# A change to a kernel

A Trainium2 kernel in raw Bass. Each change is traced through the code before it is run; then its result is given, and at the end why.

## The inputs

From the reference program:

~~~python
kernel_name = 'mk_adaln_d1_jaxref_r4_47b42b'
~~~

The reference program's inputs, by name, type and shape:

~~~text
L0_attn_input_: float32 [4, 512, 512]
L0_attn_in_proj_w: float32 [3136, 512]
L0_attn_conv1d_weight: float32 [2048, 1, 4]
L0_attn_conv1d_bias: float32 [2048]
L0_attn_z_bias: float32 [1024]
L0_attn_D: float32 [64]
L0_attn_out_proj_w: float32 [512, 1024]
L0_ffn_weight: float32 [512, 512]
L0_ffn_bias: float32 [512]
L0_c: float32 [4, 512]
L0_wmod: float32 [512, 3072]
~~~

## The kernel

This version passes the check below. Parts that the changes do not touch are left out, as marked.

~~~python
from contextlib import ExitStack
import concourse.bass as bass
from concourse import mybir
F32 = mybir.dt.float32
# ... lines 5 to 10 stand in the diff
HD = DI // NH
HG = NH // NG
KC = D // P
Q = 64
NC = L // Q
GP = NG // 2
U_TOK = 2 * Q
UPS = L // U_TOK
STEPS = GP * NB
NU = STEPS * UPS
NT = 6
KS = 4
# ... lines 23 to 27 left out
R_NEG, R_POS, R_ALL = 64, 80, 84
# ... lines 29 to 40 left out
def wait(eng, sem, count):
    if not isinstance(count, int) or count > 0:
        eng.wait_ge(sem, count)
class Shared:
    pass
def overlaid(nc, ctx, name, shape):
    with nc.sbuf_tensor(name, shape, F32R) as early:
        pass
    late = ctx.enter_context(nc.sbuf_tensor(name + "_place", shape, F32))
    return early, late
def adaln_kernel(nc, x, w_in, conv_w, conv_b, z_bias, d_skip, w_out, w_ffn, b_ffn, cond, w_mod, out):
    with ExitStack() as ctx:
        s = Shared()
        def sb(name, shape, dt=F32):
            return ctx.enter_context(nc.sbuf_tensor(name, shape, dt))
# ... lines 56 to 58 left out
        s.A, s.DB, s.XT, s.GB = (s.bank[4], s.bank[5], s.bank[0]), s.bank[1], s.bank[2], s.bank[3]
        s.ident = sb("ident", [P, P])
        s.mod_t = sb("mod_t", [P, 4, KC, NB])
        s.h_hi = sb("h_hi", [P, NB, KC, L], F32R)
        s.h_lo, h_place = overlaid(nc, ctx, "h_lo", [P, NB, KC, L])
# ... lines 64 to 77 left out
        s.ga, s.bias, s.alpha = late[:, 0:4, :, :].rearrange("p b k n -> p b (k n)"), *(
            late[:, 4 + i, :, :].rearrange("p k n -> p (k n)") for i in range(2))
# ... lines 80 to 83 left out
        s.wend = sb("wend", [P, GP, NB, UPS, 2 * HG])
# ... lines 85 to 89 left out
        with nc.Block() as block:
            @block.sync
            def _(sp):
# ... lines 93 to 95 left out
            def _(pe):
# ... lines 97 to 99 left out
            def _(act):
# ... lines 101 to 103 left out
            def _(dve):
# ... lines 105 to 107 left out
            def _(pool):
# ... lines 109 to 111 left out
    def sb(name, shape, dt=F32):
        return ctx.enter_context(nc.sbuf_tensor("t_" + name, shape, dt))
    def sem(name):
        return ctx.enter_context(nc.semaphore("t_" + name))
# ... lines 116 to 134 left out
def first_part(nc, s, outer, x, w_in, conv_w, conv_b, z_bias, d_skip, cond, w_mod):
    def sem(name):
        return outer.enter_context(nc.semaphore("p_" + name))
# ... lines 138 to 143 stand in the diff
    gs, ga = kept("gs", [P, 2, NB, KC]), kept("ga", [P, 2, NB, KC])
    with ExitStack() as ctx:
        def sb(name, shape, dt=F32):
            return ctx.enter_context(nc.sbuf_tensor("p_" + name, shape, dt))
        c4, th4, row = sb("c4", [NB, D]), sb("th4", [NB, D]), sb("row", [P, 2, D])
        wa_raw, xn2, _ = sb("wa_raw", [NH, D]), sb("xn2", [P, 2, D]), sb("pad5", [P, 4, D])
        wraw, wst = sb("wraw", [P, 2, D]), sb("wst", [P, 2, 2 * P])
        stage, hf = sb("stage", [R_ALL, 2 * HG * Q]), sb("hf", [P, 2, L])
        wm = sb("wm", [P, KC, 2 * D])
        xt, xn = sb("xt", [P, 4, D]), sb("xn", [P, 2, D])
        lstage, _ = sb("lstage", [R_ALL, 2 * U_TOK]), sb("pad2", [P, P])
        wa_hi, wa_lo, _ = sb("wa_hi", [P, KC, 3 * NH], F32R), sb("wa_lo", [P, KC, 3 * NH], F32R), sb("pad3", [P, 2, P])
        hf2 = sb("hf2", [P, 2, L])
# ... lines 157 to 163 stand in the diff
    zero_sc = sem("zero_sc")
    gate_abs, gate_v, gate_pe, gate_ready = sem("gate_abs"), sem("gate_v"), sem("gate_pe"), sem("gate_ready")
    ln_bn, ln_st, ln_eps, ln_rs, ln_n = sem("ln_bn"), sem("ln_st"), sem("ln_eps"), sem("ln_rs"), sem("ln_n")
    t_pe, h_act = sem("t_pe"), sem("h_act")
    h_lo = [sem("h_lo_pool"), sem("h_lo_dve")]
    wa_pe, wa_act, wa_dve, gpc_half = sem("wa_pe"), sem("wa_act"), sem("wa_dve"), sem("gpc_half")
    wt_pe, w_act, w_pool = sem("wt_pe"), sem("w_act"), sem("w_pool")
    a_pe, we_pe, we_ev = sem("a_pe"), sem("we_pe"), sem("we_ev")
    a_exp, a_act, a_v = ([sem(f"{n}{i}") for i in range(2)] for n in ("a_exp", "a_act", "a_v"))
    N_SMALL = 10 + 2
    A_DT, A_SUM, A_END, A_LO = 13, 14, 15, 16
    B_HI, B_EA, B_CD, B_WE = 1, 2, 3, 4
# ... lines 176 to 183 stand in the diff
    LOW_ON_DVE = (5, 7)
    ROOTS = ((0, 4), (4, 6), (6, 8), (8, 12), (12, 16))
    MOD, DTB = s.bank[6], s.bank[7]
# ... lines 187 to 192 left out
    def lows(n):
        own = sum(m in LOW_ON_DVE for m in range(n + 1))
        return n + 1 - own, own
    def wait_low(eng, n):
        on_pool, on_dve = lows(n)
        wait(eng, h_lo[0], on_pool)
        wait(eng, h_lo[1], on_dve)
# ... lines 200 to 206 left out
    MODA = MOD[:, P:3 * P]
# ... lines 208 to 215 left out
    def sync(sp):
# ... lines 217 to 227 left out
        def load_weights(t):
            if t >= 2:
                sp.wait_ge(wt_pe, 2 * (t - 2) + 2)
            first = tile_rows(0, W_TILE[t])
# ... lines 232 to 270 left out
    def store_decays(sp, pb):
        rows2 = slice(pb * P, pb * P + P)
        hi, sums, ea = (s.chain[:, pb, i, :] for i in (2, 3, 4))
# ... lines 274 to 290 left out
    def gpsimd(pool):
# ... lines 292 to 298 left out
        def constant_shapes():
# ... lines 300 to 318 left out
            pool.affine_select(out=even, in_=even, compare_op=ALU.is_ge, fill=0.0,
                               base=17, pattern=[[0, 2], [0, Q]], channel_multiplier=-1).then_inc(konst, 1)
            pool.wait_ge(konst, 8)
            pool.affine_select(out=odd, in_=odd, compare_op=ALU.is_ge, fill=0.0,
                               base=-18, pattern=[[0, 2], [0, Q]], channel_multiplier=1).then_inc(konst, 1)
        def chunk_starts():
            cmv = chunk_on[:, :].rearrange("p (c q) -> p c q", q=Q)
            pool.wait_ge(konst, 9)
            pool.affine_select(out=cmv, in_=cmv, compare_op=ALU.not_equal, fill=0.0,
                               base=0, pattern=[[0, NC], [1, Q]], channel_multiplier=0).then_inc(konst, 1)
        def low_part(n):
            b, k = n // KC, n % KC
            pool.wait_ge(h_act, n + 1)
            pool.tensor_tensor(s.h_lo[:, b, k, :], hf_of(n), s.h_hi[:, b, k, :].bitcast(F32),
                               ALU.subtract).then_inc(h_lo[0], 1)
        def roots(n):
            a, b = ROOTS[n]
            pool.wait_ge(ln_st, b)
            pool.tensor_scalar(rstd[:, a:b, 0:1], mv[:, a:b, 1:2], EPS, None, ALU.add).then_inc(ln_eps, 1)
# ... lines 338 to 340 left out
        def weights(n):
            t, w = W_TILE[n // 2], slice(2 * (n % 2), 2 * (n % 2) + 2)
            pool.wait_ge(w_act, n + 1)
            pool.tensor_tensor(s.w_lo[:, t, w, :], wst[:, n % 2, :].rearrange("p (k r) -> p k r", k=2),
                               s.w_hi[:, t, w, :].bitcast(F32), ALU.subtract).then_inc(w_pool, 1)
        constant_shapes()
        pool.wait_ge(konst, 9)
# ... lines 348 to 361 left out
        for n in range(8, 12):
            weights(n)
# ... lines 364 to 371 stand in the diff
        dve.wait_ge(ln_bn, i + 1)
        dve.bn_aggr(mv[:, i, :], st[:, i, :]).then_inc(ln_st, 1)
    def vector(dve, convolve, silu):
# ... lines 375 to 382 left out
        dve.scalar_tensor_tensor(out=c4[:, :], in0=th4[:, :], scalar=1.0, in1=c4[:, :],
                                 op0=ALU.add, op1=ALU.mult).then_inc(cond_step, 1)
        dve.wait_ge(cond_step, 3)
        dve.wait_ge(zero_sc, 1)
        dve.tensor_scalar(scT[:, :, 0:NB], MOD[:, 0:KC * NB].rearrange("p (k b) -> p k b", k=KC),
                          0.5, None, ALU.mult).then_inc(cond_step, 1)
        def modulation(n):
            dve.wait_ge(mod_pe, 1)
            dve.tensor_scalar(s.mod_t[:, n, :, :].rearrange("p (j i) b -> p j i b", j=2), early_columns((CA, SA)[n]),
                              1.0 - n % 2, None, ALU.add).then_inc(mod_ready, 1)
        def normalize(i):
            dve.wait_ge(ln_rs, rooted(i))
            if i >= 4:
                dve.wait_ge(t_pe, i - 3)
            dve.tensor_scalar(xn_of(i), x_of(i), mv[:, i, 0:1], rstd[:, i, 1:2],
                              ALU.subtract, ALU.mult).then_inc(ln_n, 1)
        def low_part(n):
            b, k = n // KC, n % KC
            dve.wait_ge(h_act, n + 1)
            dve.tensor_tensor(s.h_lo[:, b, k, :], hf_of(n), s.h_hi[:, b, k, :].bitcast(F32),
                              ALU.subtract).then_inc(h_lo[1], 1)
        for i in range(4):
# ... lines 405 to 410 stand in the diff
                          wa_hi[:, :, 64:128].bitcast(F32), ALU.subtract).then_inc(wa_dve, 1)
        for i in range(4, 7):
# ... lines 413 to 431 left out
        dve.tensor_scalar(s.gpc[:, :, :], s.gpc[:, :, :], 0.5, None, ALU.mult).then_inc(gpc_half, 1)
# ... lines 433 to 498 left out
    def decays(act, pb):
        end, hi, pl, ea = (s.chain[:, pb, i, :] for i in (1, 2, 3, 4))
# ... lines 501 to 517 left out
    def scalar(act, linear, tanh):
        act.wait_ge(d_c, 16)
        act.activation(th4[:, :], c4[:, :], ACT.Tanh, scale=0.5).then_inc(cond_step, 1)
        def make_h(n):
# ... lines 522 to 524 left out
            scale, bias = s.mod_t[:, 0, k, b:b + 1], s.mod_t[:, 1, k, b:b + 1]
# ... lines 526 to 593 left out
    def turn_rows(pe, late):
        pe.wait_ge(sec_cp, 1 + late)
        dst = MOD if late else MODA
# ... lines 597 to 599 left out
    def dt_inputs(pe, pb, q):
# ... lines 601 to 603 left out
        first = 64 - 64 * q
# ... lines 605 to 731 left out
def tile_order():
# ... lines 733 to 738 left out
    for p, (n, t) in enumerate(places):
        if n >= STEPS:
            continue
        for part in range(2):
            half = 2 * p + part
# ... lines 744 to 748 left out
TILES, PART_AT, TILE_END = tile_order()
TILE_NO = {nt: k for k, nt in enumerate(TILES)}
# ... lines 751 to 773 left out
def main_part(nc, s, outer, start, x, w_in, w_out, w_ffn, b_ffn):
    with ExitStack() as ctx:
        def sb(name, shape, dt=F32):
            return ctx.enter_context(nc.sbuf_tensor("m_" + name, shape, dt))
        def sem(name):
            return outer.enter_context(nc.semaphore("m_" + name))
        m_ = Shared()
        xs, Bt = sb("xs", [P, 2, 2, L]), sb("Bt", [P, 2, L])
        Ct, cv = sb("Ct", [P, 2, L]), sb("cv", [P, 3, L])
# ... lines 783 to 796 stand in the diff
        dd_ready = sem("dd_ready")
        in_done, lin_done, tap_done, conv_done, tanh_done, silu_done = (
# ... lines 799 to 807 stand in the diff
        NP = NWP + NWO + NWF
        m_.in_done, m_.silu_done, m_.exp_done, m_.m_done, m_.yd_done, m_.xt_done, m_.t1_done = (
            in_done, silu_done, exp_done, m_done, yd_done, xt_done, t1_done)
        m_.g_done, m_.yo_done, m_.y_out, m_.y_stored, m_.w_lo_done, m_.w_copied, m_.d_done = (
            g_done, yo_done, y_out, y_stored, w_lo_done, w_copied, d_done)
        def tok(u):
            return slice((u % UPS) * U_TOK, (u % UPS + 1) * U_TOK)
        def chunk(u, c):
            first = (u % UPS) * U_TOK + c * Q
            return slice(first, first + Q)
# ... lines 818 to 821 left out
        def rows_of(i):
            r = (i - NWP) // 2 % 4
            return slice(r * P, (r + 1) * P)
        def high_of(i):
            half = slice(2 * (i % 2), 2 * (i % 2) + 2)
            if i < NWP:
                return s.w_hi[:, W_ORDER[i % 12 // 2], half, :]
            return s.h_hi[:, (i - NWP) // 8, half, rows_of(i)]
        def low_of(i):
            half = slice(2 * (i % 2), 2 * (i % 2) + 2)
            if i < NWP:
                return s.w_lo[:, W_ORDER[i % 12 // 2], half, :]
# ... lines 834 to 839 stand in the diff
            ea_v = s.ea_d.rearrange("(b g q h) t -> b g q h t", b=NB, g=GP, q=2)
            dd_v = s.dd_d.rearrange("(b g q h) t -> b g q h t", b=NB, g=GP, q=2)
# ... lines 842 to 846 left out
            def load_decays(u):
                gp, b = u // (NB * UPS), u // UPS % NB
                for c in range(2):
                    first = R_POS + 2 * c
                    sp.dma_start(s.R[first:first + 2, u % 2, :, :].bitcast(F32).rearrange("r q (h s) -> r (q h) s", s=Q),
                                 a_v[:, b, gp, :, chunk(u, c)]).then_inc(rl_ready[u % 2], 16)
                for r in range(2):
                    first = R_NEG + HG * r
                    sp.dma_start(s.Lm[first:first + HG, u % 2, :, :].bitcast(F32),
                                 na_v[r, b, gp, :, :, tok(u)]).then_inc(rl_ready[u % 2], 16)
            def load_scales(n):
                for q in range(2):
                    for_heads = ea_v[n % NB, n // NB, q].unsqueeze(1).broadcast_to([HG, HD, L])
                    sp.dma_start(ea[:, n % 2, q, :], for_heads).then_inc(ea_ready[n % 2], 16)
            def load_skips(n):
                wait(sp, t1_done, 2 * n)
# ... lines 863 to 865 left out
            def load_weights(gp, i):
                t = W_ORDER[i]
                src = w_x[gp, t] if t < 2 else w_bc[t - 2, gp] if t < 4 else w_z[gp, t - 4]
# ... lines 869 to 872 left out
                sp.dma_start(wraw[:, i % 2, :], src).then_inc(wraw_ready[i % 2], 16)
            def load_last_weights(j):
                r, hh = j % 4, j // 4
                if j == 0:
                    sp.wait_ge(start.we_ev, 2 * UPS)
                if hh < 2:
                    src = w_out[r * P:(r + 1) * P, hh * D:(hh + 1) * D]
                else:
                    src = w_ffn[r * P:(r + 1) * P, :]
# ... lines 882 to 899 left out
            for v in range(-2, NU):
# ... lines 901 to 936 left out
                if v == 61:
# ... lines 938 to 941 left out
                    sp.dma_start(s.bias, b_ffn.rearrange("(o n) -> o n", o=1).broadcast_to([P, D])).then_inc(s.d_bias, 16)
            sp.wait_ge(d_done, 2 * NU)
# ... lines 944 to 947 left out
        def store_last(sp):
            y_v = s.y_d.rearrange("(g q p) t -> g p q t", q=2, p=P)
            sp.wait_ge(y_out, 2 * STEPS)
            sp.dma_start(y_v[GP - 1][:, :, (NB - 1) * L:NB * L], t1[:, :, :]).then_inc(y_stored, 16)
        def tensor(pe, tail):
            def project(k, part):
                n, t = TILES[k]
                if part == 0:
                    if n % NB == 0 and n >= NB:
                        pe.wait_ge(w_lo_done, (n // NB - 1) * 12 + 2 * W_ORDER.index(t) + 2)
                    if n < NB:
                        pe.wait_ge(start.w_pool, start.weights_ready(t))
# ... lines 960 to 963 left out
                    wait(pe, silu_done, k - 2)
                for m in range(6 * part, 6 * part + 6):
                    kc, w, h = m // 3, (s.w_hi, s.w_hi, s.w_lo)[m % 3], (s.h_hi, s.h_lo, s.h_hi)[m % 3]
# ... lines 967 to 969 left out
            def decay(u, q):
                if q == 0:
                    pe.wait_ge(rl_ready[u % 2], 64 * (u // 2 + 1))
                wait(pe, exp_done, 2 * u + q)
                pe.matmul(DB[:, :], s.Lm[:, u % 2, q, :], s.R[:, u % 2, q, :], start=True, stop=True).then_inc(d_done, 1)
            def turn_x(u):
                n = u // UPS
                if u % UPS == 0:
                    pe.wait_ge(silu_done, TILE_NO[n, 1] + 1)
                wait(pe, xp_done, u)
                for q in range(2):
                    ins = pe.transpose(XT[:, q * P:(q + 1) * P], xs[:, n % 2, q, tok(u)], s.ident[:, :])
                ins.then_inc(xt_done, 1)
            def turn_b(u):
                n = u // UPS
# ... lines 985 to 1002 stand in the diff
                pe.wait_ge(xw_done, u + 1)
                pe.wait_ge(bt_read, u + 1)
# ... lines 1005 to 1036 stand in the diff
                if half == 0:
                    if i < NWP:
                        pe.wait_ge(wraw_ready[raw % 2], 16 * (raw // 2 + 1))
# ... lines 1040 to 1043 left out
                wait(pe, w_copied, i)
                for k in range(2):
                    ins = pe.transpose(XT[:, k * P:(k + 1) * P], src[:, (2 * half + k) * P:(2 * half + k + 1) * P], s.ident[:, :])
                ins.then_inc(w_pe, 1)
            def alpha():
                pe.wait_ge(ones_ready, 1)
# ... lines 1050 to 1055 stand in the diff
                u = v + 2
                for sl in range(4):
                    slot = 4 * v + sl
                    if (v, sl) == (-2, 2):
                        start.turn_sections(pe)
                    if (v, sl) == (-1, 0):
# ... lines 1062 to 1074 stand in the diff
                        decay(u, 1)
                        turn_b(u)
                    if slot + 8 in PART_AT:
                        project(*PART_AT[slot + 8])
                    if sl == 1 and u < NU:
                        if slot >= 1 and piece_at(slot - 1) is not None:
                            pe.wait_ge(w_copied, piece_at(slot - 1) + 1)
                        if v in (-2, 5):
                            pe.wait_ge(start.we_ev, UPS if v < 0 else 2 * UPS)
# ... lines 1084 to 1093 stand in the diff
                    if (v, sl) == (NU - 1, 1):
                        alpha()
        def scalar(act, tail):
            def linear(k):
# ... lines 1098 to 1100 left out
                wait(act, silu_done, k - 2)
                scale, bias = (s.gpc[:, gp, o + KS - 1:o + KS], s.gpc[:, gp, o + KS:o + KS + 1]) if t < 4 else (0.5, s.gpc[:, gp, 16 + t:17 + t])
                act.activation(cv[:, k % 3, :], A[k % 3][:, :], ACT.Identity, scale=scale, bias=bias).then_inc(lin_done, 1)
# ... lines 1104 to 1109 left out
            def exponent(u, q):
                act.wait_ge(d_done, 2 * u + q + 1)
                wait(act, yd_done, u - 1)
                act.activation(M[:, u % 2, q, :], DB[:, :], ACT.Exp).then_inc(exp_done, 1)
            def spread(u):
# ... lines 1115 to 1126 stand in the diff
                act.wait_ge(w_pe, i + 1)
                if i >= NWP + NWO:
                    act.wait_ge(in_done, TILE_NO[LAST - 1, 4] + 1)
                    act.activation(s.sign[:, 2 * half:2 * half + 2, rows_of(i)], turned, ACT.Copy, scale=2.0, bias=-1.0).then_inc(w_copied, 1)
                    return
                wait(act, w_lo_done, i - 1)
                if i < 2:
                    act.wait_ge(start.w_pool, 2 * NT)
                act.activation(high_of(i), turned, ACT.Copy)
                act.activation(wst[:, half, :], XT[:, 0:256], ACT.Copy).then_inc(w_copied, 1)
            def magnitudes(r):
                act.wait_ge(s.raw_ready[NWO // 2 + r], 16)
# ... lines 1139 to 1145 stand in the diff
                    slot = 4 * v + sl
                    if (v, sl) == (-2, 2):
                        start.gate_sizes(act)
                    if (v, sl) == (-1, 0):
                        start.gate_rows(act)
                    if slot >= 1 and piece_at(slot - 1) is not None:
                        weights(piece_at(slot - 1))
                    if (v, sl) == (2, 1):
# ... lines 1154 to 1159 stand in the diff
                        exponent(u, 0)
                        spread(u)
                    if sl == 3 and u < NU:
# ... lines 1163 to 1166 left out
                    if sl == 3 and v in SIGN_AT:
                        magnitudes(SIGN_AT[v])
                    if (v, sl) in ((60, 0), (61, 0)):
# ... lines 1170 to 1172 left out
            act.activation(s.alpha, XT[:, :], ACT.Copy).then_inc(s.al_done, 1)
        def vector(dve, tail):
            def convolve(k):
# ... lines 1176 to 1178 left out
                for tap in range(KS - 2, -1, -1):
# ... lines 1180 to 1182 left out
                    ins = dve.scalar_tensor_tensor(out=cv[:, k % 3, lag:], in0=A[k % 3][:, 0:L - lag],
                                                   scalar=s.gpc[:, gp, o:o + 1], in1=cv[:, k % 3, lag:],
                                                   op0=ALU.mult, op1=ALU.add)
                    ins.then_inc(conv_done if tap == 0 else tap_done, 1)
            def silu(k):
                n, t = TILES[k]
                dve.wait_ge(tanh_done, k + 1)
                if t < 2 and n >= 2:
                    dve.wait_ge(xt_done, UPS * (n - 1))
                    dve.wait_ge(t1_done, 2 * n - 2)
                if t == 2 and n >= 2:
                    dve.wait_ge(g_done, UPS * (n - 1))
                if t == 3 and n >= 2:
                    dve.wait_ge(yo_done, UPS * (n - 1))
                if t >= 4:
                    wait(dve, y_out, 2 * n)
                    dve.wait_ge(start.a_pe, 2)
                dst = (xs[:, n % 2, 0, :], xs[:, n % 2, 1, :], Bt[:, n % 2, :], Ct[:, n % 2, :], gate[:, 0, :], gate[:, 1, :])[t]
                dve.scalar_tensor_tensor(out=dst, in0=A[k % 3][:, :], scalar=1.0, in1=cv[:, k % 3, :],
                                         op0=ALU.add, op1=ALU.mult).then_inc(silu_done, 1)
            def mix(u, q):
# ... lines 1204 to 1235 stand in the diff
                dve.wait_ge(s_part, n * (NC - 2) + w)
                dve.tensor_tensor(S[:, m % 4, :], S1[:, c, :], added, ALU.add).then_inc(s_new, 1)
            def signs(r):
# ... lines 1239 to 1241 left out
                dve.tensor_scalar(s.wdiag[:, r, :], s.ident[:, :], s.wsum[:, r:r + 1], 1.0 / D, ALU.mult, ALU.mult).then_inc(s.w_diag, 1)
            start.vector(dve, convolve, silu)
            for v in range(-2, NU):
                for sl in range(4):
                    slot = 4 * v + sl
                    if (v, sl) == (-2, 2):
                        start.mlp_columns(dve)
                    if (v, sl) == (-2, 3):
                        start.gate_values(dve)
                    if (v, sl) == (-1, 1):
                        start.skips(dve, 0)
                    if sl == 1 and 0 <= v + 1 < NU:
# ... lines 1254 to 1264 left out
                    if (v, sl) == (-1, 3):
                        start.softplus(dve, 1)
                    if (v, sl) == (0, 3):
                        start.finish_times(dve, 1)
                    if (v, sl) == (1, 3):
                        start.sums(dve, 1)
                    if (v, sl) == (2, 3):
                        start.low_sums(dve, 1)
                    if (v, sl) == (4, 3):
                        start.skips(dve, 1)
                    if sl == 3 and v - 1 in SIGN_AT:
                        signs(SIGN_AT[v - 1])
                    if (v, sl) == (NU - 1, 0):
# ... lines 1278 to 1285 stand in the diff
        def gpsimd(pool, tail):
            def weigh(u):
                n, i = u // UPS, u % UPS
                pool.wait_ge(xp_done, u + 1)
                wait(pool, st_done, u)
# ... lines 1291 to 1299 stand in the diff
                if w == 0 or w == NC - 1:
                    return
                pool.wait_ge(cd_ready[b // 2], 32)
                pool.wait_ge(s_new, n * (NC - 1) + w)
                pool.tensor_tensor(S1[:, c, :].rearrange("p (h d) -> p h d", h=HG),
                                   S[:, (m - 1) % 4, :].rearrange("p (h d) -> p h d", h=HG),
                                   cd[:, b // 2, gp, :, b % 2 * NC + w].unsqueeze(2).broadcast_to([P, HG, HD]), ALU.mult).then_inc(s_part, 1)
            def skip(n, q):
                if q == 0:
                    pool.wait_ge(silu_done, TILE_NO[n, 1] + 1)
                    pool.wait_ge(dd_ready, 32 * (n + 1))
                    wait(pool, y_stored, 16 * n)
# ... lines 1312 to 1321 stand in the diff
                pool.wait_ge(t2_done, 2 * n + q + 1)
                pool.tensor_tensor(t1[:, q, :], t1[:, q, :], gate[:, q, :], ALU.mult).then_inc(y_out, 1)
# ... lines 1324 to 1330 left out
            start.gpsimd(pool)
            for v in range(-2, NU):
# ... lines 1333 to 1338 stand in the diff
                for sl in range(2):
                    slot = 4 * v + sl
                    if slot >= 1 and piece_at(slot - 1) is not None:
                        split(piece_at(slot - 1))
                if v >= 4 and m == 0:
                    gate_out(done, 0)
                if v + 2 < NU:
                    weigh(v + 2)
                    fade(v + 2, 0)
                if v >= 4 and m == 0:
                    gate_out(done, 1)
                if v > 0 and i == (2 if n == 0 else 1):
# ... lines 1351 to 1357 stand in the diff
                    tail.low_y(pool, Step(0, v - 60))
        m_.store_last, m_.close = store_last, close
        m_.sync, m_.tensor, m_.scalar, m_.vector, m_.gpsimd = sync, tensor, scalar, vector, gpsimd
        return m_
def load_tail_y(nc, s, sp, b, t):
    y_v = s.y_d.rearrange("(k p) (b t n) -> b t p k n", p=P, b=NB, t=L // P)
    sp.dma_start(s.yt[t].rearrange("p a (k n) -> p (a k) n", n=P), y_v[b, t]).then_inc(s.d_y[t], 16)
def load_gate(s, sp, g, b):
    sp.dma_start((s.ga, s.gb)[g][:, b, :], s.g_d[g, b:b + 1, :].broadcast_to([P, D])).then_inc((s.d_ga, s.d_gb)[g][b], 16)
# ... lines 1367 to 1369 left out
def tail_part(nc, s, ctx, main, x, out):
    def sb(name, shape, dt=F32):
        return ctx.enter_context(nc.sbuf_tensor("t_" + name, shape, dt))
    def sem(name):
        return ctx.enter_context(nc.semaphore("t_" + name))
    KI, TT = DI // P, L // P
    hf, h_hi = sb("hf", [P, 2, KC, P]), sb("h_hi", [P, 2, KC, P], F32R)
    h_lo = sb("h_lo", [P, 2, KC, P], F32R)
    f1, o, small = sb("f1", [P, 2, D]), sb("o", [P, 2, D]), sb("small", [P, D])
    xn, _ = sb("xn", [P, 2, D]), sb("rest", [P, D])
    st_, mv, rstd = (small[:, a:a + 2 * n].rearrange("p (i n) -> p i n", i=2) for a, n in ((0, 6), (12, 2), (16, 3)))
    half, down = small[:, 22:23], small[:, 23:25]
# ... lines 1382 to 1386 left out
    konst, gb_read, scaled = sem("konst"), sem("gb_read"), sem("scaled")
    yhi_done, ylo_done, op_done = sem("yhi_done"), sem("ylo_done"), sem("op_done")
    gated, x2_done, bn_done, st_done, eps_done, pw_done, rs_done, xn_done = (
        sem(n) for n in ("gated", "x2_done", "bn_done", "st_done", "eps_done", "pw_done", "rs_done", "xn_done"))
    tr_done, hf_done, hhi_done, hlo_done, ffn_done, f1_done, res_done, o_done = (
        sem(n) for n in ("tr_done", "hf_done", "hhi_done", "hlo_done", "ffn_done", "f1_done", "res_done", "o_done"))
# ... lines 1393 to 1397 left out
    FIRST, LAST = Step(0, 0), Step(NB - 1, TT - 1)
# ... lines 1399 to 1435 left out
    def scalar(act):
        def normalize(st):
# ... lines 1438 to 1441 left out
            act.activation(rstd[:, st.b % 2, 2:3], down[:, st.b % 2:st.b % 2 + 1], ACT.Copy,
                           scale=rstd[:, st.b % 2, 1:2]).then_inc(rs_done, 1)
            act.wait_ge(rs_done, st.n(1, 1))
            act.activation(xn[:, st.b % 2, :], x2[:, st.b, :], ACT.Identity, scale=rstd[:, st.b % 2, 1:2],
                           bias=rstd[:, st.b % 2, 2:3]).then_inc(xn_done, 1)
        def modulated(st, k, dst):
            return act.activation(dst[:, st.b % 2, k, :], TB[st.b % 2][:, k * P:(k + 1) * P], ACT.Identity,
                                  scale=s.mod_t[:, 2, k, st.gp].unsqueeze(1), bias=s.mod_t[:, 3, k, st.gp].unsqueeze(1))
# ... lines 1450 to 1583 left out
    def total(eng, st):
# ... lines 1585 to 1663 left out
~~~

## The check

Each version is built for the chip and then run in the instruction-level simulator with its race detector on. The run must end, and the outputs must be finite and agree with the reference within bounds. A version can fail by a data race, a semaphore race, a deadlock, NaN or inf, wrong values, a read of memory that it has not written, or a refusal by the build. The simulator fills memory that was never written with NaN and refuses most reads of bytes that still belong to an earlier tile.

## Change 1, to the kernel above

~~~diff
--- before.py
+++ after.py
@@ -5,6 +5,7 @@
 F32R = mybir.dt.float32r
 ALU = mybir.AluOpType
 ACT = mybir.ActivationFunctionType
+AX = mybir.AxisListType
 P = 128
 NB, L, D = 4, 512, 512
 DI, NG, NS, NH = 1024, 8, 64, 64
@@ -138,6 +139,7 @@
     def kept(name, shape):
         return outer.enter_context(nc.sbuf_tensor("p_" + name, shape, F32))
     chunk_on = kept("chunk_on", [P, L])
+    s.own_half = kept("own_half", [P, 2])
     scT, st, mv, rstd = kept("scT", [P, KC, 32]), kept("st", [P, 16, 6]), kept("mv", [P, 16, 2]), kept("rstd", [P, 16, 2])
     half, dcol, cde = kept("half", [P, 1]), kept("dcol", [P, 1]), kept("cde", [P, 2, NC])
     grow = kept("grow", [2 * NB * KC, P])
@@ -157,7 +159,7 @@
     d_c, d_wa, d_small, d_gate = sem("d_c"), sem("d_wa"), sem("d_small"), sem("d_gate")
     d_scr, d_dd = [sem(f"d_scr{i}") for i in range(2)], [sem(f"d_dd{i}") for i in range(2)]
     d_x, d_wm, d_w = [sem(f"d_x{i}") for i in range(4)], [sem(f"d_wm{i}") for i in range(2)], [sem(f"d_w{i}") for i in range(2)]
-    konst, kcopy, zeroed = sem("konst"), sem("kcopy"), sem("zeroed")
+    konst, kcopy = sem("konst"), sem("kcopy")
     cond_step = sem("cond_step")
     mod_pe, mod_ready = sem("mod_pe"), sem("mod_ready")
     sec_pe, sec_cp = sem("sec_pe"), sem("sec_cp")
@@ -176,8 +178,8 @@
     a_skip = sem("a_skip")
     SA, CA, GA, SB, CB, GB = range(6)
     start = Shared()
-    start.d_scr, start.d_dd, start.h_lo, start.w_pool, start.zeroed, start.kcopy, start.we_ev = (
-        d_scr, d_dd, h_lo, w_pool, zeroed, kcopy, we_ev)
+    start.d_scr, start.d_dd, start.h_lo, start.w_pool, start.kcopy, start.we_ev = (
+        d_scr, d_dd, h_lo, w_pool, kcopy, we_ev)
     start.w_act, start.h_act, start.wt_pe, start.sec_pe, start.a_pe, start.d_gate, start.gpc_half = w_act, h_act, wt_pe, sec_pe, a_pe, d_gate, gpc_half
     W_TILE = (0, 1, 2, 3, 5, 4)
     W_BANK = (6, 2, 0, 5, 7, 0)
@@ -364,8 +366,6 @@
         pool.wait_ge(a_v[0], A_DT)
         for n in range(8, 16):
             low_part(n)
-        pool.wait_ge(t_pe, 16)
-        pool.memset(s.Xp[:, :, :, :], 0.0).then_inc(zeroed, 1)
     def statistics(dve, i):
         dve.wait_ge(x_ready(i), 16 * (i // 8 + 1))
         dve.bn_stats(st[:, i, :], x_of(i)).then_inc(ln_bn, 1)
@@ -405,6 +405,8 @@
             statistics(dve, i)
         for i in range(4):
             normalize(i)
+        dve.wait_ge(konst, 3)
+        dve.tensor_reduce(s.own_half[:, :], s.ident[:, :].rearrange("p (j e d) -> p e j d", e=2, d=HD), AX.XY, ALU.add)
         dve.wait_ge(gpc_half, 1)
         dve.wait_ge(wa_act, 1)
         dve.tensor_tensor(wa_lo[:, :, 64:128], s.bank[5][:, 0:KC * NH].rearrange("p (k h) -> p k h", k=KC),
@@ -783,14 +785,13 @@
         wraw, wst = sb("wraw", [P, 2, D]), sb("wst", [P, 2, 2 * P])
         cd = sb("cd", [P, 2, GP, HG, 2 * NC])
         dd = sb("dd", [P, 2, L])
-        ea, y1 = sb("ea", [P, 2, 2, L]), sb("y1", [P, 2, 2, L])
+        ea, y1 = sb("ea", [P, 2, 2, L]), sb("y1", [P, 2, NC, 2, Q])
         M = sb("M", [P, 2, 2, HG * Q])
-        Xp, Xw = sb("Xp", [P, 2, 2 * HG, 32]), sb("Xw", [P, 2, HG * HD])
+        Xp, S1, _, Xw = sb("Xp", [P, 2, 2 * HG * HD]), sb("S1", [P, 2, HG * HD]), sb("pad4", [P, 2 * HG * HD]), sb("Xw", [P, 2, HG * HD])
         BTs = sb("BTs", [P, P])
         gate = sb("gate", [P, 2, L])
-        S, S1 = sb("S", [P, 4, HG * HD]), sb("S1", [P, 2, HG * HD])
-        t1 = sb("t1", [P, 2, L])
-        s.Xp = Xp
+        S = sb("S", [P, 4, HG * HD])
+        t1, y2 = sb("t1", [P, 2, L]), sb("y2", [P, NC, 2, Q])
         A, DB, XT, GB, YS = s.A, s.DB, s.XT, s.GB, s.pair
         cd_ready = [sem(f"cd_ready{i}") for i in range(2)]
         rl_ready, ea_ready, wraw_ready = ([sem(f"{n}{i}") for i in range(2)] for n in ("rl_ready", "ea_ready", "wraw_ready"))
@@ -799,9 +800,10 @@
             sem(n) for n in ("in_done", "lin_done", "tap_done", "conv_done", "tanh_done", "silu_done"))
         d_done, exp_done, xt_done, xp_done, xw_done, bt_done, bt_read, g_done, m_done = (
             sem(n) for n in ("d_done", "exp_done", "xt_done", "xp_done", "xw_done", "bt_done", "bt_read", "g_done", "m_done"))
-        yd_done, st_done, yo_done, s_part, s_new, yo_scaled, y1_done = (
-            sem(n) for n in ("yd_done", "st_done", "yo_done", "s_part", "s_new", "yo_scaled", "y1_done"))
+        yd_done, st_done, yo_done, s_part, s_new, yo_scaled, y1_done, y2_done, g_first = (
+            sem(n) for n in ("yd_done", "st_done", "yo_done", "s_part", "s_new", "yo_scaled", "y1_done", "y2_done", "g_first"))
         t1_done, t2_done, y_out, y_stored = (sem(n) for n in ("t1_done", "t2_done", "y_out", "y_stored"))
+        t3_done = sem("t3_done")
         w_pe, w_copied, w_lo_done = sem("w_pe"), sem("w_copied"), sem("w_lo_done")
         ones_ready = sem("ones_ready")
         LAST = STEPS - 1
@@ -834,6 +836,8 @@
             return s.h_lo[:, (i - NWP) // 8, half, rows_of(i)]
         def n_new(u, c):
             return (u // UPS) * (NC - 1) + min(2 * (u % UPS) + c + 1, NC - 1)
+        def own(e):
+            return YS[:, :, :].rearrange("p c (q x) -> p (c q) x", x=2 * P)[:, :, e * Q:(e + 1) * Q]
         def sync(sp, tail):
             a_v = s.a_d.rearrange("r (b g n) t -> r b g n t", b=NB, g=GP)
             na_v = s.a_d.rearrange("r (b g q h) t -> r b g h q t", b=NB, g=GP, q=2)
@@ -985,18 +989,19 @@
                 if u % UPS == 0:
                     pe.wait_ge(silu_done, TILE_NO[n, 2] + 1)
                 wait(pe, bt_read, u)
-                pe.transpose(GB[:, 0:P], Bt[:, n % 2, tok(u)], s.ident[:, :]).then_inc(bt_done, 1)
-            def offdiagonal(u):
-                n = u // UPS
+                pe.wait_ge(xp_done, u + 1)
+                pe.transpose(XT[:, 2 * P:3 * P], Bt[:, n % 2, tok(u)], s.ident[:, :]).then_inc(bt_done, 1)
+            def offdiagonal(u, q):
+                n, group = u // UPS, slice(64 * q, 64 * q + 64)
                 for c in range(2):
                     if u % UPS == 0 and c == 0:
                         continue
                     for j in range(2):
-                        for q in range(2):
-                            group, strip = slice(64 * q, 64 * q + 64), slice(64 * j, 64 * j + 64)
-                            ins = pe.matmul(YS[strip, q, P + Q * c:P + Q * c + Q], S[group, (2 * u + c - 1) % 4, strip],
-                                            Ct[group, n % 2, chunk(u, c)], start=True, stop=True)
-                ins.then_inc(yo_done, 1)
+                        strip = slice(64 * j, 64 * j + 64)
+                        ins = pe.matmul(YS[strip, q, P + Q * c:P + Q * c + Q], S[group, (2 * u + c - 1) % 4, strip],
+                                        Ct[group, n % 2, chunk(u, c)], start=True, stop=True)
+                if q == 0:
+                    ins.then_inc(yo_done, 1)
             def states(u):
                 if u > 0:
                     pe.wait_ge(s_new, n_new(u - 1, 1))
@@ -1005,32 +1010,34 @@
                 for q in range(2):
                     for c in range(2 if u % UPS < UPS - 1 else 1):
                         half, group = slice(64 * c, 64 * c + 64), slice(64 * q, 64 * q + 64)
-                        ins = pe.matmul(YS[group, c, 256:384], BTs[half, group], Xw[half, q, :], start=True, stop=True)
+                        ins = pe.matmul(YS[group, c, 384:512], BTs[half, group], Xw[half, q, :], start=True, stop=True)
                 ins.then_inc(st_done, 1)
             def diagonal(u):
                 wait(pe, y1_done, u)
+                wait(pe, y2_done, u)
                 pe.wait_ge(s_new, n_new(u, 1))
                 pe.wait_ge(m_done, 2 * u + 2)
                 pe.wait_ge(xp_done, u + 1)
                 for q in range(2):
-                    for e in range(2):
-                        for j in range(4):
-                            for c in range(2):
-                                half, h = slice(64 * c, 64 * c + 64), 2 * j + e
-                                ins = pe.matmul(YS[32 * j:32 * j + 32, c, q * Q:(q + 1) * Q], Xp[half, u % 2, HG * q + h, :],
-                                                M[half, u % 2, q, h * Q:(h + 1) * Q], start=(e == 0), stop=(e == 1))
+                    for j in range(4):
+                        for c in range(2):
+                            half, first = slice(64 * c, 64 * c + 64), q * P + 32 * j
+                            ins = pe.matmul(YS[32 * j:32 * j + 32, c, 2 * P * q:2 * P * q + 2 * Q], Xp[half, u % 2, first:first + 32],
+                                            M[half, u % 2, q, 2 * j * Q:2 * (j + 1) * Q], start=True, stop=True)
                 ins.then_inc(yd_done, 1)
-            def gram(u):
-                n = u // UPS
-                if u % UPS == 0:
-                    pe.wait_ge(silu_done, TILE_NO[n, 3] + 1)
-                pe.wait_ge(bt_read, u + 1)
+            def gram(u, q):
+                n, group = u // UPS, slice(64 * q, 64 * q + 64)
+                if q == 1:
+                    pe.wait_ge(g_first, u + 1)
+                else:
+                    if u % UPS == 0:
+                        pe.wait_ge(silu_done, TILE_NO[n, 3] + 1)
+                    pe.wait_ge(bt_read, u + 1)
+                    wait(pe, m_done, 2 * u)
                 for c in range(2):
-                    for q in range(2):
-                        group = slice(64 * q, 64 * q + 64)
-                        ins = pe.matmul(YS[64 * c:64 * c + 64, q, 384:384 + Q], Bt[group, n % 2, chunk(u, c)],
-                                        Ct[group, n % 2, chunk(u, c)], start=True, stop=True)
-                ins.then_inc(g_done, 1)
+                    ins = pe.matmul(GB[64 * c:64 * c + 64, q * Q:(q + 1) * Q], Bt[group, n % 2, chunk(u, c)],
+                                    Ct[group, n % 2, chunk(u, c)], start=True, stop=True)
+                ins.then_inc((g_first, g_done)[q], 1)
             def weights(i):
                 raw, half = i // 2, i % 2
                 src = wraw[:, raw % 2, :] if i < NWP else raw_of(raw - NWP // 2)
@@ -1050,6 +1057,7 @@
                 pe.wait_ge(s.w_diag, 4)
                 pe.wait_ge(w_copied, NP)
                 pe.wait_ge(xp_done, NU)
+                pe.wait_ge(bt_read, NU)
                 pe.matmul(XT[:, :], s.ones[:, :], s.wdiag.rearrange("p r n -> p (r n)"), start=True, stop=True).then_inc(s.al_pe, 1)
             start.tensor(pe, project)
             for v in range(-2, NU):
@@ -1062,13 +1070,19 @@
                         start.dt_inputs(pe, 1, 1)
                         start.gate_turn(pe)
                     if sl == 0:
+                        more = 0 <= v + 1 < NU
                         if v >= 0:
                             diagonal(v)
-                            offdiagonal(v)
-                        if 0 <= v + 1 < NU:
+                        if more:
+                            gram(v + 1, 0)
+                        if v >= 0:
+                            offdiagonal(v, 1)
+                        if more:
                             states(v + 1)
-                        if 0 <= v + 1 < NU:
-                            gram(v + 1)
+                        if v >= 0:
+                            offdiagonal(v, 0)
+                        if more:
+                            gram(v + 1, 1)
                     if sl == 2 and u < NU:
                         decay(u, 0)
                     if sl == 3 and u < NU:
@@ -1084,10 +1098,12 @@
                         turn_x(u)
                     if v >= 0 and piece_at(slot) is not None:
                         if sl == 3:
-                            pe.wait_ge(xp_done, u + 1)
+                            pe.wait_ge(xp_done, min(u + 1, NU))
+                            pe.wait_ge(bt_read, min(u + 1, NU))
                         weights(piece_at(slot))
                     if (v, sl) == (4, 3):
                         pe.wait_ge(xp_done, u + 1)
+                        pe.wait_ge(bt_read, u + 1)
                         start.end_turn(pe, 1)
                     if slot in TAIL_AT:
                         tail.project(pe, *TAIL_AT[slot])
@@ -1115,12 +1131,20 @@
                 act.wait_ge(xt_done, u + 1)
                 wait(act, yd_done, u - 1)
                 wait(act, xw_done, u - 1)
-                out = Xp[:, u % 2, :, :].rearrange("p (j e) (m d) -> p j (e m) d", e=2, d=HD)[:, :, 0:4:3, :]
-                act.activation(out, XT[:, 0:2 * P].rearrange("p (j e d) -> p j e d", e=2, d=HD), ACT.Copy).then_inc(xp_done, 1)
+                act.activation(Xp[:, u % 2, :], XT[:, 0:2 * P], ACT.Copy).then_inc(xp_done, 1)
+            def take_own(u):
+                n, i = u // UPS, u % UPS
+                act.wait_ge(yd_done, u + 1)
+                act.wait_ge(yo_done, u + 1)
+                act.wait_ge(st_done, min(u + 2, NU))
+                if i % 2 == 0:
+                    wait(act, t3_done, 2 * n - 2 + i // 2 + 1)
+                act.activation(y2[:, 2 * i:2 * i + 2, :, :].rearrange("p c q s -> p (c q) s"), own(0),
+                               ACT.Identity, scale=s.own_half[:, 0:1], bias=0.0).then_inc(y2_done, 1)
             def copy_b(u):
                 act.wait_ge(bt_done, u + 1)
                 wait(act, st_done, u)
-                act.activation(BTs[:, :], GB[:, 0:P], ACT.Copy).then_inc(bt_read, 1)
+                act.activation(BTs[:, :], XT[:, 2 * P:3 * P], ACT.Copy).then_inc(bt_read, 1)
             def weights(i):
                 half = i % 2
                 turned = XT[:, 0:256].rearrange("p (k r) -> p k r", k=2)
@@ -1139,7 +1163,6 @@
                 wait(act, s.w_abs, r)
                 act.activation(s.wabs, raw_of(NWO // 2 + r), ACT.Abs, accum_out=s.wsum[:, r:r + 1]).then_inc(s.w_abs, 1)
             start.scalar(act, linear, tanh)
-            act.wait_ge(start.zeroed, 1)
             for v in range(-2, NU):
                 u = v + 2
                 for sl in range(4):
@@ -1154,6 +1177,8 @@
                         start.decays(act, 1)
                     if (v, sl) == (5, 0):
                         start.end_copy(act, 1)
+                    if sl == 1 and v >= 0:
+                        take_own(v)
                     for k in due(slot, {t: 1 for t in range(NT)}):
                         linear(k)
                     if sl == 2 and u < NU:
@@ -1204,32 +1229,31 @@
                 dve.wait_ge(exp_done, 2 * u + q + 1)
                 dve.wait_ge(g_done, u + 1)
                 m = M[:, u % 2, q, :].rearrange("p (h s) -> p h s", s=Q)
-                g = YS[:, q, 384:384 + Q].unsqueeze(1).broadcast_to([P, HG, Q])
+                g = GB[:, q * Q:(q + 1) * Q].unsqueeze(1).broadcast_to([P, HG, Q])
                 dve.tensor_tensor(m, m, g, ALU.mult).then_inc(m_done, 1)
             def collect(u):
                 n, i = u // UPS, u % UPS
-                dve.wait_ge(yd_done, u + 1)
-                dve.wait_ge(yo_done, u + 1)
-                dve.wait_ge(g_done, min(u + 2, NU))
+                dve.wait_ge(y2_done, u + 1)
                 first = 1 if i == 0 else 0
-                dst, scale = (v[:, n % 2, :, tok(u)].rearrange("p q (c s) -> p c q s", c=2) for v in (y1, ea))
-                own = YS[:, :, 0:P].rearrange("p c (q s) -> p c q s", q=2)
+                dst = y1[:, n % 2, 2 * i:2 * i + 2, :, :]
+                flat = dst.rearrange("p c q s -> p (c q) s")
+                scale = ea[:, n % 2, :, tok(u)].rearrange("p q (c s) -> p c q s", c=2)
                 off = YS[:, :, P:2 * P].rearrange("p q (c s) -> p c q s", c=2)
                 if i == 0:
                     dve.wait_ge(ea_ready[n % 2], 32 * (n // 2 + 1))
                     wait(dve, y_out, 2 * n - 2)
-                    dve.tensor_copy(dst[:, 0, :, :], own[:, 0, :, :])
+                    dve.tensor_scalar(flat[:, 0:2, :], own(1)[:, 0:2, :], s.own_half[:, 1:2], None, ALU.mult).then_inc(yo_scaled, 1)
                 dve.tensor_tensor(dst[:, first:, :, :], off[:, first:, :, :], scale[:, first:, :, :], ALU.mult).then_inc(yo_scaled, 1)
-                dve.wait_ge(yo_scaled, u + 1)
-                dve.tensor_tensor(dst[:, first:, :, :], own[:, first:, :, :], dst[:, first:, :, :], ALU.add).then_inc(y1_done, 1)
+                dve.wait_ge(yo_scaled, u + n + 2)
+                dve.scalar_tensor_tensor(out=flat[:, 2 * first:, :], in0=own(1)[:, 2 * first:, :], scalar=s.own_half[:, 1:2],
+                                         in1=flat[:, 2 * first:, :], op0=ALU.mult, op1=ALU.add).then_inc(y1_done, 1)
             def update(u, c):
                 n, w, m = u // UPS, 2 * (u % UPS) + c, 2 * u + c
                 if w == NC - 1:
                     return
                 dve.wait_ge(st_done, u + 1)
-                wait(dve, yd_done, u)
-                dve.wait_ge(g_done, u + 1)
-                added = YS[:, c, 256:384]
+                wait(dve, y2_done, u)
+                added = YS[:, c, 384:512]
                 if w == 0:
                     dve.tensor_copy(S[:, m % 4, :], added).then_inc(s_new, 1)
                     return
@@ -1278,8 +1302,9 @@
                         tail.residual(dve, Step(0, 0))
         def close(dve):
             dve.wait_ge(y1_done, NU)
-            dve.wait_ge(t1_done, 2 * STEPS)
-            dve.tensor_tensor(t1[:, :, :], t1[:, :, :], y1[:, LAST % 2, :, :], ALU.add).then_inc(t2_done, 2)
+            dve.wait_ge(t3_done, 2 * STEPS)
+            total = t1[:, :, :].rearrange("p q (m s) -> p q m s", s=Q)
+            dve.tensor_tensor(total, total, y1[:, LAST % 2, :, :, :].rearrange("p m q s -> p q m s"), ALU.add).then_inc(t2_done, 2)
             dve.wait_ge(t2_done, 2 * STEPS)
             dve.wait_ge(silu_done, len(TILES))
             dve.tensor_tensor(t1[:, :, :], t1[:, :, :], gate[:, :, :], ALU.mult).then_inc(y_out, 2)
@@ -1291,9 +1316,9 @@
                 if u == 0:
                     pool.wait_ge(start.kcopy, 4)
                 pool.wait_ge(start.we_ev, UPS if u < 2 * UPS else 2 * UPS)
-                src = Xp[:, u % 2, :, :].rearrange("p (j e) (m d) -> p j (e m) d", e=2, d=HD)[:, :, 0:4:3, :]
-                w = s.wend[:, n // NB, n % NB, i, :].rearrange("p (j e) -> p j e", e=2).unsqueeze(3).broadcast_to([P, HG, 2, HD])
-                pool.tensor_tensor(Xw[:, :, :].rearrange("p q (j e d) -> p (q j) e d", e=2, d=HD), src, w, ALU.mult).then_inc(xw_done, 1)
+                src = Xp[:, u % 2, :].rearrange("p (h d) -> p h d", d=HD)
+                w = s.wend[:, n // NB, n % NB, i, :].unsqueeze(2).broadcast_to([P, 2 * HG, HD])
+                pool.tensor_tensor(Xw[:, :, :].rearrange("p q (h d) -> p (q h) d", d=HD), src, w, ALU.mult).then_inc(xw_done, 1)
             def fade(u, c):
                 n, b, gp = u // UPS, u // UPS % NB, u // (UPS * NB)
                 w, m = 2 * (u % UPS) + c, 2 * u + c
@@ -1312,10 +1337,18 @@
                     start.wait_low(pool, 4 * NB - 1)
                 pool.tensor_tensor(t1[:, q, :], xs[:, n % 2, q, :], dd[:, q, :], ALU.mult).then_inc(t1_done, 1)
             def sum_up(n, q):
+                total = t1[:, q, :].rearrange("p (m s) -> p m s", s=Q)
+                pool.wait_ge(t3_done, 2 * n + 2)
                 if q == 0:
                     pool.wait_ge(y1_done, UPS * (n + 1))
+                pool.tensor_tensor(total, total, y1[:, n % 2, :, q, :], ALU.add).then_inc(t2_done, 1)
+            def sum_own(n, half):
+                m = slice(half * NC // 2, (half + 1) * NC // 2)
+                total = t1[:, :, :].rearrange("p q (m s) -> p q m s", s=Q)[:, :, m, :]
+                pool.wait_ge(y2_done, UPS * n + 2 * half + 2)
+                if half == 0:
                     pool.wait_ge(t1_done, 2 * n + 2)
-                pool.tensor_tensor(t1[:, q, :], t1[:, q, :], y1[:, n % 2, q, :], ALU.add).then_inc(t2_done, 1)
+                pool.tensor_tensor(total, total, y2[:, m, :, :].rearrange("p m q s -> p q m s"), ALU.add).then_inc(t3_done, 1)
             def gate_out(n, q):
                 if q == 0:
                     pool.wait_ge(silu_done, TILE_NO[n, 4] + 1)
@@ -1333,6 +1366,8 @@
                 n, i = v // UPS, v % UPS
                 done, m = v // UPS - 1, v % UPS
                 if v >= 4 and m == 0:
+                    sum_own(done, 1)
+                    sum_up(done, 0)
                     sum_up(done, 1)
                 if 0 <= v + 1 < NU:
                     fade(v + 1, 1)
@@ -1351,7 +1386,10 @@
                     skip(n, 0)
                     skip(n, 1)
                 if v >= 0 and i == UPS - 1 and n < LAST:
-                    sum_up(n, 0)
+                    sum_own(n, 0)
+                if v == NU - 1:
+                    sum_own(n, 0)
+                    sum_own(n, 1)
                 if v in (60, 61):
                     if v == 61:
                         pool.wait_ge(w_pe, NWP + NWO + 4)
~~~

### Trace

1. The diff in order.
- `AX` alias. `own_half` [P,2] kept.
- `zeroed` goes, with the pool `t_pe` wait, the Xp memset and Act's wait.
- DVE reduces `ident` into `own_half` after `konst` 3.
- `Xp` shrinks, `S1` moves beside it, `pad4` and `y2` are added, `y1` becomes chunk-major.
- New semaphores `y2_done`, `g_first`, `t3_done`.
- `turn_b`/`copy_b` move from GB to XT[:,256:384]; `gram` moves from YS to GB and is split by q.
- States move to YS columns 384:512; diagonal writes 128-wide strips; offdiagonal is split by q.
- Act gains `take_own`; DVE `collect`, `update` and `close` change; Pool gains `sum_own`, and `sum_up` moves.

2. Shapes. HD=16, HG=8, NC=8, UPS=4, STEPS=16, NU=64. Diagonal for q, j multiplies Xp columns q*128+32j..+32 (heads 2j, 2j+1) by M columns 2jQ..2(j+1)Q (the same heads). Of the 32x128 result, even-head rows are wanted in columns 0:64, odd in 64:128. `own(0)` and `own(1)` view YS as [P,4,256] and take those columns. `own_half[p,e]` is 1 where p's head parity is e, since the ident row has its single 1 at (j,e,d)=p. The sum own(0)*half0 + own(1)*half1 selects correctly. YS columns per bank: 0:128 q=0, 128:256 off, 256:384 q=1, 384:512 states. They are disjoint and fill 512.

3. Row tiles in one bank. Diagonal uses rows 64c into bank c; offdiagonal rows 64q into bank q; states rows 64c into bank c. Each YS bank meets only one row tile. Do the two grams collide in GB? They use rows 64q in the same bank, and `pe.wait_ge(g_first, u + 1)` stands before q=1. The next q=0 waits `m_done, 2*u`, which follows `g_done`. The Trainium skill's warning on different row tiles is met.

4. GB readers. `mix(u)` waits `g_done` u+1, set by q=1's last matmul after q=0. Gram for u=1 waits m_done 2, for u=63 126. Closed against PE overwriting and bank collision.

5. XT readers. turn_b(u) waits `xp_done` u+1, so spread(u) has read 0:256. Can turn_x(u+1) overwrite the bank while copy_b(u) reads? At v=-1, sl 0, gram(0,0) waits `bt_read` 1 before turn_x(1) at sl 1; at middle v, bt_read v+2 precedes turn_x(v+2). Pieces at sl 3 wait xp_done and `bt_read` min(u+1,NU); end_turn and alpha wait too. A slot-0 piece is closed by turn_x's `w_copied` wait. Does this block ACT? spread(u) at sl 2 precedes the later copy, and weights run one slot later; no cycle. Other start routines' banks are left out.

6. YS readers. take_own(v) waits yd_done v+1, yo_done v+1 and st_done min(v+2,64): off q=1 lies before states, and PE completes in order, as the skill states for matmuls. So every YS write of the round is complete. collect waits y2_done v+1, update(v+1) waits y2_done v+1, hence ACT and DVE never read the banks together. Diagonal(v+1) waits y1_done v+1, y2_done v+1 and s_new. For v=-1, update(0) needs only st_done 1, with no off or take_own. Closed.

7. Counts in collect. Step n's first unit has two `yo_scaled` increments, others one: through u the total is (u+1)+(n+1) = u+n+2. u=0 gives 2, u=5 gives 8 and u=63 gives 80. For i=0, flat[:,0:2] is written by tensor_scalar, and the in-place add covers flat[:,2:]. Each DVE instruction has one PSUM tensor.

8. y2 and t1. take_own for n=0 waits -1 and 0, skipped by `wait`. At n=1, i=0 waits t3_done 1 (sum_own(0,0), chunks 0:4); i=2 waits 2 (chunks 4:8). sum_own(n,0) waits y2_done 4n+2 and t1_done 2n+2; half 1 waits 4n+4. sum_up waits t3_done 2n+2; gate_out waits t2_done. Pool issues sum_own(n,0) at v=4n+3, half 1 at v=4n+4, both for n=15 at v=63; take_own(4n+6) needs only half 1 issued at pool v=4n+4. The y1 slot is reused two steps later behind y_out 2n-2. `close` waits t3_done 32, y1_done 64. No cycle appears.

9. Does ACT stall on itself in take_own? It needs states(v+1), behind gram(v+1,0) and silu of tile 3 at a step start, which needs an ACT tanh. The old update at sl 1 already waited on that gram before DVE could go on, so silu lies before it in DVE order, its tanh normally earlier. The due table is left out.

10. Overlay bytes, taking both parts from one base. First part: xn 61440, lstage 65536, wa_hi 67072, pad3 73216, hf2 74240..78336. Main: wraw 22528 and wst 26624 coincide, M 53248, Xp 61440 (2048 B), S1 63488, pad4 64512, Xw 65536 as before, gate 67072, S 71168, t1 73216 (was 74240), y2 77312..81408. Xp lies on xn: with the memset and t_pe wait gone, what orders ACT's first Xp write after PE read xn? spread(0) waits xt_done 1, from a PE transpose later than all t_pe ones. S1's first write waits s_new, later still.

11. y2's first KiB lies on hf2, read by Pool low_part to n=15 and by DVE. take_own(0) waits st_done 2, behind xw_done 2 from Pool weigh, queued after low_part(15); each Q7 is FIFO, and completion joins all cores. DVE's low parts precede mix(0), which yd_done 1 needs. ACT itself writes hf2. t1's skip keeps `start.wait_low`. Closed.

12. Did `zeroed` guard more? ACT's other early main writes: cv lies in pad5 space, M waits d_done behind PE's transposes, BTs in pad2, wst waits w_pool 2*NT. Every Xp column is now copied, so no zero fill is needed. Growth in declared sizes is 4096-1024+8 = 3080 B; the total cannot be formed.

13. own_half is written on DVE after konst 3; the Pool lines that raise konst to 3 are left out, and so is ident's number among them. Its readers come behind later DVE increments (m_done through yd_done). Reduce [P,2,4,16] over XY gives [P,2]. Identity with a pointer scale is already used in the tail.

14. No printed line breaks. The riskiest accesses are y2 over hf2, closed by the xw_done to st_done chain, and the shared XT bank, closed by bt_read. Residual doubt lies in konst 3 and the unseen start and tail banks. A pass is expected.

Verdict before the run: it passes the check (chance of passing: 79 in 100).

### Result

The version passed the check. It also gave the right result on a Trainium2 chip.

## Why change 1 passed

A near version failed with a data race:

~~~text
RaceCondition: Single-core race (core 0)
READ(p_wa_hi) without proper synchronization with prior op WRITE(m_Xw) which is Pool instruction #54, but this READ is only synchronized with Pool instructions through #53.
Prior Instruction I-11757 :  PL TensorTensor wait:S[p_we_ev]>=4 out=[dt.float32@m_Xw_set:[[256, 128], [1, 256]]] in=[dt.float32@m_Xp_set:[[512, 128], [1, 256]], dt.float32@wend_set:[[1024, 128], [1, 16], [0, 16]]] op=AluOpType.mult  update:S[m_xw_done]++1
[cut]
~~~

From that version to this one:

~~~diff
--- before.py
+++ after.py
@@ -787,11 +787,10 @@
         dd = sb("dd", [P, 2, L])
         ea, y1 = sb("ea", [P, 2, 2, L]), sb("y1", [P, 2, NC, 2, Q])
-        y2 = sb("y2", [P, NC, 2, Q])
         M = sb("M", [P, 2, 2, HG * Q])
-        Xp, _, Xw = sb("Xp", [P, 2, 2 * HG * HD]), sb("pad4", [P, 8]), sb("Xw", [P, 2, HG * HD])
+        Xp, S1, _, Xw = sb("Xp", [P, 2, 2 * HG * HD]), sb("S1", [P, 2, HG * HD]), sb("pad4", [P, 2 * HG * HD]), sb("Xw", [P, 2, HG * HD])
         BTs = sb("BTs", [P, P])
         gate = sb("gate", [P, 2, L])
-        S, S1 = sb("S", [P, 4, HG * HD]), sb("S1", [P, 2, HG * HD])
-        t1 = sb("t1", [P, 2, L])
+        S = sb("S", [P, 4, HG * HD])
+        t1, y2 = sb("t1", [P, 2, L]), sb("y2", [P, NC, 2, Q])
         A, DB, XT, GB, YS = s.A, s.DB, s.XT, s.GB, s.pair
         cd_ready = [sem(f"cd_ready{i}") for i in range(2)]
@@ -1137,4 +1136,6 @@
                 n, i = u // UPS, u % UPS
                 act.wait_ge(yd_done, u + 1)
+                act.wait_ge(yo_done, u + 1)
+                act.wait_ge(st_done, min(u + 2, NU))
                 if i % 2 == 0:
                     wait(act, t3_done, 2 * n - 2 + i // 2 + 1)
@@ -1233,7 +1234,5 @@
             def collect(u):
                 n, i = u // UPS, u % UPS
-                dve.wait_ge(yd_done, u + 1)
-                dve.wait_ge(yo_done, u + 1)
-                wait(dve, st_done, min(u + 2, NU))
+                dve.wait_ge(y2_done, u + 1)
                 first = 1 if i == 0 else 0
                 dst = y1[:, n % 2, 2 * i:2 * i + 2, :, :]
@@ -1254,6 +1253,5 @@
                     return
                 dve.wait_ge(st_done, u + 1)
-                wait(dve, yd_done, u)
-                wait(dve, yo_done, u)
+                wait(dve, y2_done, u)
                 added = YS[:, c, 384:512]
                 if w == 0:
~~~

For the reported pair it holds because `Xw` keeps its old place although `Xp` halves and `y2` is new. From one common base, `M` ends at 61440 bytes, `Xp` takes 2048, `S1` 1024 and `pad4` 1024, so `Xw` fills 65536..66560. That is exactly `lstage`; `wa_hi` starts at 67072. The line is `Xp, S1, _, Xw = ...`, together with `y2` declared last, after `t1`.

The near version put `y2` (4096 bytes) before `M` and a 32-byte `pad4` after `Xp`. By the same count `Xw` then fills 67616..68640, inside `wa_hi` (67072..70144). The message names that pair: a READ of `p_wa_hi` against I-11757, the Pool `TensorTensor` of `weigh`, whose wait is `p_we_ev` at 4. The reader is likely a PE matmul in `start.dt_inputs(pe, 1, 1)` at `(v, sl) == (-1, 0)`, whose body is left out; nothing orders the two accesses.

In the passing version `gate` and `S` cover `wa_hi` and `wa_lo`. `dve.wait_ge(start.a_pe, 2)` guards `gate`, provided that those matmuls raise `a_pe` (the lines that raise it are left out); `st_done`, raised behind those matmuls on the PE queue, guards `S`. The rule, no unordered READ and WRITE of shared bytes, comes from the message; the offsets come from the code.

The trace in hindsight. The forecast was right. Step 10 decided the overlay: its offsets recount correctly, including `Xw` at 65536 and `wa_hi` at 67072. It did not follow `Xw` onto `lstage`, or `gate` and `S` onto `wa_hi` and `wa_lo`, and step 14 named other places as riskiest, so the near version's fault was only partly covered. Step 11 closes `y2` over `hf2` correctly through `xw_done` 2 and `st_done` 2. Step 9 rested on a guess ("normally earlier") and the left-out `due` table; step 13 on left-out `konst` lines; step 5 left other start routines' banks open. The pass settles these for the simulator, and the chip run gave the right result.

To carry over. When buffers of a later phase lie over those of an earlier one, recount the byte offset of every resized or added buffer and of every buffer declared after it, and for each new overlap find what orders the late writer after the early readers and writers, such as a wait or an explicit drain.
